# A change to a kernel

A Trainium2 kernel in raw Bass. Each change is traced through the code before it is run; then its result is given, and at the end why.

## The inputs

From the reference program:

~~~python
kernel_name = 'mk_flamingo_gated_d1_seqx_r4_f73c15'
~~~

The reference program's inputs, by name, type and shape:

~~~text
x: float32 [64, 128, 256]
ctx_768: float32 [64, 128, 192]
g_xattn: float32 [1]
g_ffn: float32 [1]
L0_xattn_wq: float32 [256, 256]
L0_xattn_bq: float32 [256]
L0_xattn_wk: float32 [192, 256]
L0_xattn_bk: float32 [256]
L0_xattn_wv: float32 [192, 256]
L0_xattn_bv: float32 [256]
L0_xattn_wo: float32 [256, 256]
L0_xattn_bo: float32 [256]
L0_ffn_router_w: float32 [32, 256]
L0_ffn_router_b: float32 [32]
L0_ffn_weights1: float32 [32, 256, 64]
L0_ffn_bias1: float32 [32, 64]
L0_ffn_weights2: float32 [32, 64, 256]
L0_ffn_bias2: float32 [32, 256]
~~~

## The kernel

This version passes the check below. Parts that the changes do not touch are left out, as marked.

~~~python
import concourse.bass as bass
from concourse import mybir
from concourse.alu_op_type import AluOpType as ALU
from contextlib import ExitStack
F32, F16, BF16 = mybir.dt.float32, mybir.dt.float16, mybir.dt.bfloat16
U32, I32 = mybir.dt.uint32, mybir.dt.int32
ACT = mybir.ActivationFunctionType
X = mybir.AxisListType.X
P = 128
BATCHES, D, DC = 64, 256, 192
HEADS, DH = 16, 16
E, H = 32, 64
GB = 4
GROUPS = BATCHES // GB
GT = GB * P
TOKENS = BATCHES * P
KT = D // P
HP = HEADS // 2
STACK = 3 * DH
# ... lines 20 to 23 left out
VW = DH + 2
WS = 8.0
# ... lines 26 to 38 left out
SLICE = E // GROUPS
class Group:
    def __init__(self, off):
        self.off = off
        self.par, self.tri = off % 2, off % 3
    def plus(self, d):
        return Group(self.off + d)
    def real(self):
        return 0 <= self.off < GROUPS
    def count(self, per, k=0):
        return self.off * per + k
    def halved(self, per, k=0):
        return (self.off // 2) * per + k
    def thirds(self, per, k=0):
        return (self.off // 3) * per + k
def wait(eng, sem, value):
    if isinstance(value, int) and value <= 0:
        return
    eng.wait_ge(sem, value)
def build(nc, x, ctx_t, g2, wq, bq, wk, bk, wv, bv, wo, bo, rw, rb, w1, b1, w2, b2, out):
    es = ExitStack()
    with es:
# ... lines 61 to 79 left out
        wq_s = sb("wq_s", [P, 2, KT, D], F16)
        wk_s = sb("wk_s", [P, 2, 2, D], F16)
        wv_s = sb("wv_s", [P, 2, 2, D], F16)
        wo_s = sb("wo_s", [P, 2, KT, D], F16)
        rw_s = sb("rw_s", [P, 2, KT, E], F16)
        rb_b = sb("rb_b", [P, E])
        bqk = sb("bqk", [P, 2, KT])
        bqk8 = sb("bqk8", [P, 2, KT])
        bvc = sb("bvc", [P, KT])
        gbias = sb("gbias", [P, D])
        gate = sb("gate", [P, 2])
        tg = sb("tg", [P, 2])
        b1c = sb("b1c", [P, E])
        b2hl = sb("b2hl", [E, 2, D], F16)
        w1s = sb("w1s", [P, 2, E * KT * P], F16)
        w2s = sb("w2s", [P, 2, E * D], F16)
        w1r = sb("w1r", [P, SLICE * KT * H])
        w2r = sb("w2r", [P, SLICE * D])
# ... lines 98 to 102 left out
        st1 = sb("st1", [P, GB, 6])
        mv1 = sb("mv1", [P, GB, 2])
# ... lines 105 to 128 left out
        wraw = xn2
        wraw2 = xres
        ot_flat = ot[:].rearrange("p a n -> p (a n)")
        bvb = ot_flat[:, 0:KT * P].rearrange("p (k n) -> p k n", k=KT)
        bo_b = ot_flat[:, 2 * P:2 * P + D]
        b2raw = ot_flat[0:E, 4 * P:4 * P + D]
        rw_raw = ot_flat[:, 6 * P:6 * P + KT * E].rearrange("p (k e) -> p k e", k=KT)
# ... lines 136 to 154 left out
        carry_v = sb("carry_v", [P, 4])
# ... lines 156 to 163 left out
        trow = w1r[0:1, 0:2 * P].bitcast(U32).rearrange("p (a b) -> p a b", a=2)
# ... lines 165 to 174 left out
        hs = ks[:].rearrange("p a k t -> p (a k t)")[:, 0:2 * P].rearrange("p (g t) -> p g t", g=2)
        S = [pb("S0"), pb("S1")]
# ... lines 177 to 183 stand in the diff
        s_ready s_max mt_ready m_done st_ready exp_done av_ready av_out o_ready nrm_r nrm_done at_ready
        at_hi at_lo xb_done y_ready x2_done ln2_st ln2_mv ln2_sm xn2_done x2t_ready x2t_hi x2t_lo
        lg_ready lg_done route hot_done rk_ready rk_read rk_link pos_done ids_done
        ew_r8 ew_hi ew_lo
        t_link p_rows t_cols t_tr t_rows
        f_norm f_t f_hi f_lo f_h f_hs f_hr f_hlo f_y f_yr f_out f_carry""".split()
        s_ = {n: sem(n) for n in names}
        x_in = [sem("x_in0"), sem("x_in1")]
        y_in = [sem("y_in0"), sem("y_in1")]
        xr_in = [sem("xr_in0"), sem("xr_in1")]
        ew_in = sem("ew_in")
# ... lines 195 to 216 left out
        def tiles_schedule(eng, fstep, lead, experts=(), scale=1):
            words, held = {}, {}
            def tiles(t):
                def get(d):
# ... lines 221 to 223 left out
                    if d in experts and j not in held:
                        held[j] = eng.snap(((words[j // PACK] >> (5 * (j % PACK))) & (E - 1)) * scale)
                    return (j, j % NG, j // NG, held.get(j))
                return get
            for t in range(-lead, TILES + 4):
                if experts and 0 <= t < TILES and t % PACK == 0:
                    words[t // PACK] = load_row(eng, 0, t // PACK, 1, E ** PACK - 1)[0]
# ... lines 231 to 238 stand in the diff
                wait(sp, s_["xn_done"], a.count(1))
                sp.dma_start(xin[:, :, :],
                             x[a.count(GB):a.count(GB, GB), :, :].rearrange("b p n -> p b n")).then_inc(x_in[a.par], 16)
                wait(sp, s_["y_hi"], a.count(3))
# ... lines 243 to 258 stand in the diff
            for buf in range(3):
                for t in range(KT):
                    sp.dma_start(kstk[64 * t + STACK:64 * t + STACK + 1, buf, :, :],
                                 ms_row[:].unsqueeze(1).to_broadcast([1, HP, GT])).then_inc(s_["row_in"], 16)
            sp.wait_ge(s_["row_in"], 16 * 6)
            def send_max(n1):
                if n1.real():
                    wait(sp, s_["m_done"], n1.count(1, 1))
                    for half in range(2):
                        sp.dma_start(qstk[64 * half + STACK:64 * half + STACK + 1, n1.tri, :, :],
                                     mrow[HP * half:HP * half + HP, :]).then_inc(m_in[n1.par], 16)
            def step(s):
                a, n1, g = s.plus(3), s.plus(1), s
                if s.off > -4:
                    load_x(s.plus(4))
                if a.real():
                    for t in range(KT):
                        wait(sp, s_["q_hi"], a.count(2, t + 1))
                        sp.dma_start(q_image[a.par, t, 1].rearrange("d j n -> j d n"), qs[:, 0, t, :]
                                     ).then_inc(q_out, 16)
                    for t in range(KT):
                        wait(sp, s_["q_lo"], a.count(2, t + 1))
                        sp.dma_start(q_image[a.par, t, 0].rearrange("d j n -> j d n"), qs[:, 1, t, :]
                                     ).then_inc(q_out, 16)
                    for t in range(KT):
                        wait(sp, s_["k_hi"], a.count(2, t + 1))
                        sp.dma_start(k_image[a.par, t, 0].rearrange("d j n -> j d n"), ks[:, 0, t, :]
                                     ).then_inc(k_out, 16)
                    for t in range(KT):
# ... lines 288 to 297 stand in the diff
                        for t in range(KT):
                            rows_of = 64 * t
# ... lines 300 to 305 left out
                    stack(qstk[:, a.tri, :, :], q_image[a.par], 1)
                    wait(sp, k_out, a.count(64, 64))
                    stack(kstk[:, a.tri, :, :], k_image[a.par], 0)
                if n1.real():
# ... lines 310 to 315 stand in the diff
            for n in range(2):
                sp.dma_start(b2s[n:n + 1, :], b2hl[:, n, :]).then_inc(s_["b2_rows"], 16)
# ... lines 318 to 351 left out
        def _(pool):
# ... lines 353 to 385 left out
            g_.affine_select(out=ident[:], in_=ident[:], compare_op=ALU.not_equal, fill=1.0, base=0,
                             pattern=[[1, P]], channel_multiplier=-1).then_inc(s_["pool_set"], 1)
            pool.wait_ge(s_["pool_set"], 1)
            def norm_scale(mv, st, ve, rs, nm, shift, k0):
                link = s_[st]
                g_.tensor_tensor(ve, mv[:, :, 1], eps_c[:], ALU.add).then_inc(link, 1)
# ... lines 392 to 394 left out
                g_.tensor_tensor(nm, mv[:, :, 0], rs, ALU.mult).then_inc(link, 1)
                wait(pool, link, k0(3))
                g_.tensor_tensor(shift, nm, minus[:], ALU.mult).then_inc(link, 1)
                wait(pool, link, k0(4))
            def step(s):
                nxt, a, p, g, f, r = s.plus(4), s.plus(3), s.plus(2), s, s.plus(-1), s.plus(-2)
                if a.real():
                    wait(pool, y_in[a.par], a.halved(16, 16))
                    wait(pool, s_["v_ready"], a.count(2))
                    wait(pool, s_["k_ready"], a.count(2))
                    zeros = zero_e[:, 0:1].to_broadcast([P, GT])
                    g_.tensor_tensor(ys[:, 0, :], yin[:, 0, :], zeros, ALU.add).then_inc(s_["y_t"], 1)
                    g_.tensor_tensor(ys[:, 2, :], yin[:, 1, :], zeros, ALU.add).then_inc(s_["y_t"], 1)
                    wait(pool, s_["y_t"], a.count(2, 2))
                    g_.tensor_tensor(ys[:, 1, :], yin[:, 0, :], ys[:, 0, :], ALU.subtract).then_inc(s_["y_hi"], 1)
                    wait(pool, s_["y_hi"], a.count(3, 1))
                    sent = a.plus(-6)
                    if sent.real():
# ... lines 413 to 428 stand in the diff
                    g_.tensor_tensor(ids[:], ids[:], group_c[:], ALU.add).then_inc(s_["ids_done"], 1)
                    norm_scale(mv2, "ln2_sm", ve2[:], x2[:, f.par, :, D], nm2[:], x2[:, f.par, :, D + 1], lambda k: f.count(4, k))
                    wait(pool, s_["ids_done"], f.count(2, 1))
                    g_.tensor_tensor(x2[:, f.par, :, D + 2].bitcast(I32), ids[:], zero_ids[:], ALU.add).then_inc(s_["ids_done"], 1)
                    wait(pool, s_["x2t_ready"], f.count(2))
                    carry(4 + s.par)
                    for b in range(GB):
                        last = g_.tensor_scalar(xn2[:, b, :], x2[:, f.par, b, 0:D], x2[:, f.par, b, D:D + 1],
                                                x2[:, f.par, b, D + 1:D + 2], ALU.mult, ALU.add)
                    last.then_inc(s_["xn2_done"], 1)
                if g.real():
                    wait(pool, xr_in[g.par], g.halved(16, 16))
                    if g.off == 0:
                        pool.wait_ge(s_["gb_done"], 1)
                    g_.tensor_tensor(xres[:, :, :], xres[:, :, :],
                                     gbias[:].unsqueeze(1).to_broadcast([P, GB, D]), ALU.add).then_inc(s_["xb_done"], 1)
                if r.real():
                    wait(pool, s_["pos_done"], r.count(1, 1))
                    carry(2 + s.par)
# ... lines 448 to 453 stand in the diff
                    wait(pool, s_["xt_ready"], nxt.count(2))
                    carry(s.par)
                    for b in range(GB):
                        last = g_.tensor_scalar(xn[:, b, :], xin[:, b, :], rs1[:, b:b + 1], ve1[:, b:b + 1],
                                                ALU.mult, ALU.add)
                    last.then_inc(s_["xn_done"], 1)
# ... lines 460 to 473 left out
        def _(act):
            a_ = nc.scalar
# ... lines 476 to 508 stand in the diff
                a_.activation(pt[:, c % NPT, :], ST[c % 2][:], ACT.Exp,
                              scale=0.25 / (WS * WS)).then_inc(s_["exp_done"], 1)
            def attn_out(g, b):
                act.wait_ge(s_["av_ready"], g.count(CHUNKS, 4 * b + 4))
                wait(act, s_["at_ready"], g.count(2))
                a_.copy(ot[:, b, :], AV[b % 2][:]).then_inc(s_["av_out"], 1)
            def max_row(n1):
                act.wait_ge(s_["mt_ready"], n1.count(1, 1))
                prev = n1.plus(-1)
                if prev.real():
                    wait(act, m_in[prev.par], prev.halved(32, 32))
                a_.activation(mrow[:, :], M[1][0:HEADS, :], ACT.Copy, scale=-1.0 / MS).then_inc(s_["m_done"], 1)
            def expert_raw(a):
                act.wait_ge(ew_in, a.count(32, 32))
                a_.activation(w1r[:], w1r[:], ACT.Copy, scale=WS).then_inc(s_["ew_r8"], 1)
                a_.activation(w2r[:], w2r[:], ACT.Copy, scale=WS).then_inc(s_["ew_r8"], 1)
            def expert_hi(a):
                act.wait_ge(s_["ew_r8"], a.count(2, 2))
                a_.copy(w1s[:, 0, a.count(SLICE * KT * P):a.count(SLICE * KT * P, SLICE * KT * P)].rearrange("p (c u n) -> p c u n", u=2, n=H),
                        w1r[:].rearrange("p (c n) -> p c n", n=H).unsqueeze(2).to_broadcast([P, SLICE * KT, 2, H])
                        ).then_inc(s_["ew_hi"], 1)
                a_.copy(w2s[:, 0, a.count(SLICE * D):a.count(SLICE * D, SLICE * D)], w2r[:]).then_inc(s_["ew_hi"], 1)
            def xt_hi(a, t):
                act.wait_ge(s_["xt_ready"], a.count(2, t + 1))
                wait(act, s_["y_ready"], a.count(2, -6))
                a_.copy(xt[:, 0, t, :], M[t][:]).then_inc(s_["xt_hi"], 1)
            def q_hi(a, t):
                act.wait_ge(s_["q_ready"], a.count(2, t + 1))
                wait(act, q_out, a.count(64))
                a_.activation(qs[:, 0, t, :], M[t][:], ACT.Identity, bias=bqk8[:, 0, t:t + 1]).then_inc(s_["q_hi"], 1)
            def k_hi(a, t):
                act.wait_ge(s_["k_ready"], a.count(2, t + 1))
                wait(act, k_out, a.count(64))
                a_.activation(ks[:, 0, t, :], M[t][:], ACT.Identity, bias=bqk8[:, 1, t:t + 1]).then_inc(s_["k_hi"], 1)
            def x2_whole(a, f, n, t):
                act.wait_ge(s_["x2t_ready"], f.count(2, n + 1))
                act.wait_ge(s_["y_ready"], f.count(2, 2))
                if a.real():
# ... lines 547 to 553 stand in the diff
                        if c % 4 == 2 and c > 4:
                            attn_out(g, c // 4 - 1)
                    if a.real() and c in XN_AT:
                        xt_hi(a, XN_AT[c])
                    if a.real() and c in Q_AT:
# ... lines 559 to 564 stand in the diff
                    attn_out(g, 3)
                if n1.real():
                    max_row(n1)
                if g.real():
# ... lines 569 to 572 left out
                    for t in range(KT):
                        act.wait_ge(s_["at_ready"], g.count(2, t + 1))
                        a_.copy(at[:, 0, t, :], S[t][:]).then_inc(s_["at_hi"], 1)
                if a.real():
                    for t in range(2):
                        act.wait_ge(s_["v_ready"], a.count(2, t + 1))
                        wait(act, s_["av_ready"], a.count(CHUNKS, -2 * CHUNKS))
                        heads = 2 * HEADS * VW
# ... lines 581 to 589 stand in the diff
                j, n, lap, e = t
                act.wait_ge(s_["f_t"], j + 1)
                wait(act, s_["f_h"], j + (-1))
                a_.copy(gx[:, n % 2, 0, :, :], S[n % 2][:, 0:D].rearrange("p (k t) -> p k t", k=KT)).then_inc(s_["f_hi"], 1)
            def hidden(t):
# ... lines 595 to 597 left out
                a_.activation(hs[:, n % 2, :], ST[n % 2][:, 0:P], ACT.Relu, bias=b1c[:, bass.ds(e, 1)],
                              scale=1.0 / WS).then_inc(s_["f_hs"], 1)
                a_.activation(hr[H:P, n % 2, :], ST[n % 2][H:P, 0:P], ACT.Relu, bias=b1c[H:P, bass.ds(e, 1)],
                              scale=1.0 / WS).then_inc(s_["f_hr"], 1)
            def relu_out(t):
# ... lines 603 to 605 left out
                a_.activation(yr[:, n % 2, :], AV[n % 2][:, 0:D], ACT.Relu, scale=1.0 / WS).then_inc(s_["f_yr"], 1)
# ... lines 607 to 611 left out
            tiles_schedule(act, fstep, lead=0, experts=(-2,))
        @block.vector
# ... lines 614 to 638 stand in the diff
                wait(dve, s_[st_sem], g.count(GB, GB))
# ... lines 640 to 645 stand in the diff
                    wait(dve, s_["mt_ready"], n1.count(1))
                b, cc = c // 4, c % 4
                v_.reduce_max(mx[:, b, CH * cc:CH * cc + CH], S[(c + 1) % 2][:].rearrange("p (h t) -> p h t", h=CH), X
                              ).then_inc(s_["s_max"], 1)
            def rank_post(r, n):
                link = s_["rk_link"]
                if n == 0:
                    dve.wait_ge(s_["rk_ready"], r.count(1, 1))
                    v_.tensor_tensor(posn[:], M[0][:, 0:GB * E].rearrange("p (b e) -> p b e", b=GB),
                                     run[:].unsqueeze(1).to_broadcast([P, GB, E]), ALU.add).then_inc(link, 1)
                    dve.wait_ge(link, r.count(3, 1))
                    v_.tensor_tensor(run[:], M[0][:, GB * E:GB * E + E], run[:], ALU.add).then_inc(s_["rk_read"], 1)
                    v_.tensor_tensor(posn[:], posn[:], hot[:], ALU.mult).then_inc(link, 1)
# ... lines 659 to 661 left out
                if n == 2:
                    dve.wait_ge(link, r.count(3, 3))
                    pr = r.plus(-1)
                    if pr.real():
                        wait(dve, scat[pr.par], pr.halved(16 * GB, 16 * GB))
                    v_.tensor_copy(posi[:], pos[:]).then_inc(s_["pos_done"], 1)
                    dve.wait_ge(s_["rk_read"], r.count(1, 1))
            def lo_part(dst, src, hi, ready, n, done, bias=None):
                dve.wait_ge(s_[ready], n)
                if bias is None:
                    v_.tensor_tensor(dst, src, hi, ALU.subtract).then_inc(s_[done], 1)
                else:
                    v_.scalar_tensor_tensor(out=dst, in0=src, scalar=bias, in1=hi, op0=ALU.add,
                                            op1=ALU.subtract).then_inc(s_[done], 1)
# ... lines 676 to 680 left out
            def route(r, n):
# ... lines 682 to 689 left out
                if n == 2:
                    dve.wait_ge(link, r.count(5, 2))
                    v_.tensor_tensor(pick[:], pick[:], ranks_e, ALU.mult).then_inc(link, 1)
# ... lines 693 to 695 left out
                if n == 4:
                    dve.wait_ge(link, r.count(5, 4))
                    v_.tensor_tensor(hot[:], ranks_e, first[:].unsqueeze(2).to_broadcast([P, GB, E]),
                                     ALU.is_equal).then_inc(link, 1)
                if n == 5:
                    dve.wait_ge(link, r.count(5, 5))
                    v_.tensor_tensor(hots[:], hot[:], sign_e[:].unsqueeze(1).to_broadcast([P, GB, E]), ALU.mult
                                     ).then_inc(s_["hot_done"], 1)
            def step(s):
                nxt, a, n1, g, f, r = s.plus(4), s.plus(3), s.plus(1), s, s.plus(-1), s.plus(-2)
                for c in range(CHUNKS):
                    if n1.real():
                        max_chunk(n1, c)
                    if f.real() and 1 <= c <= GB:
                        v_.bn_stats(st2[:, c - 1, :], x2[:, f.par, c - 1, 0:D]).then_inc(s_["ln2_st"], 1)
                    if f.real() and c == GB + 1:
                        wait(dve, s_["xn2_done"], f.count(1))
                        stats_2(st2, mv2, "ln2_st", "ln2_mv", f, 1)
# ... lines 714 to 719 left out
                        t = Q_AT[c - 1]
                        lo_part(qs[:, 1, t, :], M[t][:], qs[:, 0, t, :], "q_hi", a.count(2, t + 1), "q_lo", bqk8[:, 0, t:t + 1])
# ... lines 722 to 738 stand in the diff
                        for b in part:
                            dve.wait_ge(s_["o_ready"], g.count(4, b + 1))
                            v_.reciprocal(rec[:, b, :], banks[b][:, :, DH]).then_inc(s_["nrm_r"], 1)
                        for b in part:
                            dve.wait_ge(s_["nrm_r"], g.count(4, b + 1))
                            v_.tensor_tensor(an[:, b, :].rearrange("p (h d) -> p h d", d=DH), banks[b][:, :, 0:DH],
                                             rec[:, b, :].unsqueeze(2).to_broadcast([P, HEADS, DH]), ALU.mult
# ... lines 746 to 751 left out
                if g.real():
                    dve.wait_ge(s_["xb_done"], g.count(1, 1))
                    pg = g.plus(-2)
                    if pg.real():
                        wait(dve, scat[pg.par], pg.halved(16 * GB, 16 * GB))
                    for t in range(2):
                        dve.wait_ge(s_["y_ready"], g.count(2, t + 1))
                        v_.scalar_tensor_tensor(out=x2[:, g.par, 2 * t:2 * t + 2, 0:D],
                                                in0=M[t][:].rearrange("p (b n) -> p b n", b=2), scalar=1.0 / WS,
                                                in1=xres[:, 2 * t:2 * t + 2, :], op0=ALU.mult, op1=ALU.add
# ... lines 762 to 805 left out
            def normed(t):
# ... lines 807 to 809 left out
                v_.tensor_scalar(gn[:, n % 2, :], gt[:, n, 0:D], gt[:, n, D:D + 1], gt[:, n, D + 1:D + 2],
                                 ALU.mult, ALU.add).then_inc(s_["f_norm"], 1)
            def moved_lo(t):
                j, n, lap, e = t
                dve.wait_ge(s_["f_hi"], j + 1)
                v_.tensor_tensor(gx[:, n % 2, 1, :, :], S[n % 2][:, 0:D].rearrange("p (k t) -> p k t", k=KT),
                                 gx[:, n % 2, 0, :, :], ALU.subtract).then_inc(s_["f_lo"], 1)
            def hidden_lo(t):
                j, n, lap, e = t
                dve.wait_ge(s_["f_hr"], j + 1)
                v_.tensor_tensor(hs[H:P, n % 2, :], hr[H:P, n % 2, :], hs[H:P, n % 2, :], ALU.subtract
                                 ).then_inc(s_["f_hlo"], 1)
            def finish(t):
# ... lines 823 to 825 left out
                v_.scalar_tensor_tensor(out=yo[n], in0=yr[:, n % 2, :], scalar=tg[:, 1:2], in1=gt[:, n, 0:D],
                                        op0=ALU.mult, op1=ALU.add)
# ... lines 828 to 832 left out
                        stage(t)
            tiles_schedule(dve, fstep, lead=1)
# ... lines 835 to 848 stand in the diff
                    wait(pe, s_["at_lo"], n1.count(2, -2))
                if c >= 2:
                    pe.wait_ge(s_["s_max"], n1.count(CHUNKS, c - 1))
            def scores_t_wait(g, c):
                if c == 0:
                    pe.wait_ge(m_in[g.par], g.halved(32, 32))
                    nv = g.plus(2)
# ... lines 856 to 858 left out
            def score_pairs(n1, g, c):
# ... lines 860 to 866 left out
                for i in range(CH):
                    cols = slice(i * P, (i + 1) * P)
                    if n1.real():
                        row, hp = 64 * (cs // 2), CH * (cs % 2) + i
                        last = t_.matmul(S[(c + 1) % 2][:, cols], qstk[row:row + STACK, n1.tri, hp, tok],
                                         kstk[row:row + STACK, n1.tri, hp, tok], start=True, stop=True)
                        if i == CH - 1:
                            last.then_inc(s_["s_ready"], 1)
                    if g.real():
                        row, hp = 64 * (ct // 2), CH * (ct % 2) + i
                        last = t_.matmul(ST[c % 2][:, cols], kstk[row:row + STACK + 1, g.tri, hp, tok],
# ... lines 878 to 880 left out
            def times_v(g, c):
# ... lines 882 to 888 left out
                for i in range(CH):
                    h = (b * HEADS + CH * cc + i) * VW
                    last = t_.matmul(AV[b % 2][32 * i:32 * i + VW, cc * P:(cc + 1) * P], v[:, g.tri, h:h + VW],
                                     pt[:, c % NPT, i * P:(i + 1) * P], start=True, stop=True)
                last.then_inc(s_["av_ready"], 1)
            def max_t(n1, a, f):
# ... lines 895 to 899 left out
                for b in range(GB):
                    last = t_.transpose(M[1][0:HEADS, b * P:(b + 1) * P], mx[:, b, :], ident[:])
                last.then_inc(s_["mt_ready"], 1)
            def normed_t(a, n1, f, t):
# ... lines 904 to 910 left out
                for b in range(GB):
                    last = t_.transpose(M[t][:, b * P:(b + 1) * P], xn[:, b, t * P:(t + 1) * P], ident[:])
# ... lines 913 to 925 left out
            def x2_t(a, f, r, t):
# ... lines 927 to 934 left out
                for b in range(GB):
                    last = t_.transpose(M[t][:, b * P:(b + 1) * P], xn2[:, b, t * P:(t + 1) * P], ident[:])
                last.then_inc(s_["x2t_ready"], 1)
            def ranks(r, a):
# ... lines 939 to 947 left out
                for b in range(GB):
                    last = t_.matmul(M[0][:, GB * E:GB * E + E], ones[:], oh[:, b * E:(b + 1) * E],
# ... lines 950 to 953 left out
            def split_matmul(bank, pairs):
                for n, (w, m) in enumerate(pairs):
                    last = t_.matmul(bank, w, m, start=(n == 0), stop=(n == len(pairs) - 1))
                return last
            THREE = ((0, 0), (1, 0), (0, 1))
            def step(s):
# ... lines 960 to 975 left out
                def heads_back(b):
                    pe.wait_ge(s_["av_out"], g.count(4, b + 1))
                    bank = (S[0], S[1], AV[0], AV[1])[b]
                    for cc in range(4):
                        last = t_.transpose(bank[:, cc * P:(cc + 1) * P], ot[:, b, cc * P:(cc + 1) * P], ident[:])
                    last.then_inc(s_["o_ready"], 1)
                def values(b):
                    tok = slice(b * P, (b + 1) * P)
                    last = split_matmul(ST[b // 2][:, (b % 2) * D:(b % 2) * D + D],
                                        [(ys[:, j, tok], wv_s[:, i, t, :]) for i, t, j in
                                         ((0, 0, 0), (1, 0, 0), (0, 0, 1), (0, 1, 2), (1, 1, 2))])
                    if b % 2:
                        last.then_inc(s_["v_ready"], 1)
                if a.real():
                    if g.real():
                        pe.wait_ge(s_["exp_done"], g.count(CHUNKS, CHUNKS))
                    elif p.real():
# ... lines 993 to 998 stand in the diff
                    wait(pe, s_["s_max"], CHUNKS * GROUPS if not n1.real() else n1.count(CHUNKS, CHUNKS))
                    heads_back(0)
# ... lines 1001 to 1006 left out
                if f.real():
                    pe.wait_ge(s_["x2t_lo"], f.count(2, 2))
                    for b in range(GB):
                        tok = slice(b * P, (b + 1) * P)
                        last = split_matmul(M[0][:, b * E:(b + 1) * E],
                                            [(x2t[:, i, t, tok], rw_s[:, j, t, :]) for t in range(KT) for i, j in THREE])
                    last.then_inc(s_["lg_ready"], 1)
                if g.real():
                    pe.wait_ge(s_["nrm_done"], g.count(4, 4))
                    for t in range(KT):
                        for b in range(GB):
                            last = t_.transpose(S[t][:, b * P:(b + 1) * P], an[:, b, t * P:(t + 1) * P], ident[:])
                        last.then_inc(s_["at_ready"], 1)
                if a.real():
                    values(3)
                if g.real():
                    if f.real():
                        pe.wait_ge(s_["lg_done"], f.count(1, 1))
                    elif a.real():
                        pe.wait_ge(s_["k_lo"], a.count(2, 2))
                    if n1.real():
                        pe.wait_ge(s_["m_done"], n1.count(1, 1))
                    for t in range(KT):
                        pe.wait_ge(s_["at_lo"], g.count(2, t + 1))
                        for b in range(GB):
                            tok = slice(b * P, (b + 1) * P)
                            for n, (i, j) in enumerate(THREE):
                                last = t_.matmul(M[b // 2][:, (b % 2) * D:(b % 2) * D + D], at[:, i, t, tok], wo_s[:, j, t, :],
                                                 start=(t == 0 and n == 0 and b % 2 == 0),
                                                 stop=(t == KT - 1 and n == 2 and b % 2 == 1))
                            if t == KT - 1 and b % 2:
                                last.then_inc(s_["y_ready"], 1)
            schedule(step)
            pe.wait_ge(s_["t_cols"], 1)
            for n in range(2):
                last = t_.transpose(M[0][0:1, n * P:(n + 1) * P], eidx[:, n:n + 1], ident[:])
            last.then_inc(s_["t_tr"], 1)
            pe.wait_ge(s_["t_rows"], 1)
            pe.wait_ge(s_["ew_lo"], 2 * GROUPS)
            pe.wait_ge(s_["ew_hi"], 2 * GROUPS)
            pe.wait_ge(s_["b2_rows"], 32)
            def moved(t):
# ... lines 1049 to 1051 left out
                for k in range(KT):
                    last = t_.transpose(S[n % 2][:, k * P:(k + 1) * P], gn[:, n % 2, k * P:(k + 1) * P], ident[:])
# ... lines 1054 to 1079 left out
def kernel(x, ctx_768, g_xattn, g_ffn, L0_xattn_wq, L0_xattn_bq, L0_xattn_wk, L0_xattn_bk, L0_xattn_wv, L0_xattn_bv,
# ... lines 1081 to 1092 left out
    w1 = np.asarray(L0_ffn_weights1)
    w2 = np.asarray(L0_ffn_weights2)
# ... lines 1095 to 1119 left out
~~~

## The check

Each version is built for the chip and then run in the instruction-level simulator with its race detector on. The run must end, and the outputs must be finite and agree with the reference within bounds. A version can fail by a data race, a semaphore race, a deadlock, NaN or inf, wrong values, a read of memory that it has not written, or a refusal by the build. The simulator fills memory that was never written with NaN and refuses most reads of bytes that still belong to an earlier tile.

## Change 1, to the kernel above

~~~diff
--- before.py
+++ after.py
@@ -177,7 +177,7 @@
         ST = [pb("ST0"), pb("ST1")]
         AV = [pb("AV0"), pb("AV1")]
         M = [pb("M0"), pb("M1")]
-        names = """consts w_in w_in2 w_raw8 w_hi w_lo g_in tanh_done bias_in bv_wide bvwo_ready
+        names = """consts w_in w_in2 bqk_in w_raw8 w_hi w_lo g_in tanh_done bias_in bv_wide bvwo_ready
         gb_a gb_done row_in pool_set av_set b2_hi b2_lo b2_rows
         ln1_st ln1_mv ln1_sm xn_done y_hi y_t xt_ready xt_hi xt_lo q_ready q_hi q_lo k_ready k_hi k_lo
         v_ready v_done
@@ -231,8 +231,6 @@
                 fstep(tiles(t))
         @block.sync
         def _(sp):
-            sp.dma_start(wraw[:, 0:2, :], wq.rearrange("(t p) n -> p t n", p=P)).then_inc(s_["w_in"], 16)
-            sp.dma_start(wraw[:, 2:4, :], wk.rearrange("(t p) n -> p t n", p=P)).then_inc(s_["w_in"], 16)
             def load_x(a):
                 if not a.real():
                     return
@@ -243,16 +241,15 @@
                 sp.dma_start(yin[:, :, :],
                              ctx_t[:, a.count(GT):a.count(GT, GT)].rearrange("(t p) n -> p t n", p=P)).then_inc(y_in[a.par], 16)
             load_x(Group(0))
-            sp.dma_start(gate[:, :], g2.partition_broadcast(P)).then_inc(s_["g_in"], 16)
-            sp.dma_start(bqk[:, 0, :], bq).then_inc(s_["bias_in"], 16)
-            sp.dma_start(bqk[:, 1, :], bk).then_inc(s_["bias_in"], 16)
+            sp.dma_start(bqk[:, 0, :], bq).then_inc(s_["bqk_in"], 16)
+            sp.dma_start(bqk[:, 1, :], bk).then_inc(s_["bqk_in"], 16)
+            sp.dma_start(wraw2[:, 0:2, :], wv.rearrange("(t p) n -> p t n", p=P)).then_inc(s_["w_in2"], 16)
             sp.dma_start(bvc[:, :], bv).then_inc(s_["bias_in"], 16)
             sp.dma_start(bo_b[:, :], bo.partition_broadcast(P)).then_inc(s_["bias_in"], 16)
             sp.dma_start(b1c[:, :], b1).then_inc(s_["bias_in"], 16)
             sp.dma_start(b2raw[:, :], b2).then_inc(s_["bias_in"], 16)
             sp.dma_start(rw_raw[:, :, :], rw.rearrange("(t p) n -> p t n", p=P)).then_inc(s_["bias_in"], 16)
             sp.dma_start(rb_b[:, :], rb.partition_broadcast(P)).then_inc(s_["bias_in"], 16)
-            sp.dma_start(wraw2[:, 0:2, :], wv.rearrange("(t p) n -> p t n", p=P)).then_inc(s_["w_in2"], 16)
             sp.dma_start(wraw2[:, 2:4, :], wo.rearrange("(t p) n -> p t n", p=P)).then_inc(s_["w_in2"], 16)
             sp.wait_ge(s_["pool_set"], 1)
             sp.dma_start(rows[PADS:PADS + P, :], pad[:, :]).then_inc(pad_out, 16)
@@ -288,10 +285,6 @@
                         wait(sp, s_["k_lo"], a.count(2, t + 1))
                         sp.dma_start(k_image[a.par, t, 1].rearrange("d j n -> j d n"), ks[:, 1, t, :]
                                      ).then_inc(k_out, 16)
-                    wait(sp, s_["ew_r8"], a.count(2))
-                    wait(sp, s_["ew_lo"], a.count(2))
-                    sp.dma_start(w1r[:, :], w1[:, a.count(SLICE * KT * H):a.count(SLICE * KT * H, SLICE * KT * H)]).then_inc(ew_in, 16)
-                    sp.dma_start(w2r[:, :], w2[:, a.count(SLICE * D):a.count(SLICE * D, SLICE * D)]).then_inc(ew_in, 16)
                 send_max(n1)
                 if a.real():
                     def stack(dst, src, first):
@@ -310,6 +303,11 @@
                     wait(sp, s_["x2_done"], n1.count(2))
                     sp.dma_start(xres[:, :, :],
                                  x[n1.count(GB):n1.count(GB, GB), :, :].rearrange("b p n -> p b n")).then_inc(xr_in[n1.par], 16)
+                if a.real():
+                    wait(sp, s_["ew_r8"], a.count(2))
+                    wait(sp, s_["ew_lo"], a.count(2))
+                    sp.dma_start(w1r[:, :], w1[:, a.count(SLICE * KT * H):a.count(SLICE * KT * H, SLICE * KT * H)]).then_inc(ew_in, 16)
+                    sp.dma_start(w2r[:, :], w2[:, a.count(SLICE * D):a.count(SLICE * D, SLICE * D)]).then_inc(ew_in, 16)
             schedule(step)
             sp.wait_ge(s_["b2_lo"], 1)
             sp.wait_ge(s_["st_ready"], CHUNKS * GROUPS)
@@ -413,16 +411,6 @@
                         wait(pool, scat[sent.par], sent.halved(16 * GB, 16 * GB))
                     g_.tensor_tensor(ys[H:P, 2, :], yin[H:P, 1, :], ys[H:P, 2, :], ALU.subtract).then_inc(s_["y_hi"], 2)
                     wait(pool, s_["y_hi"], a.count(3, 3))
-                if p.real():
-                    wait(pool, s_["ew_hi"], p.count(2, 2))
-                    o1, c1 = p.count(SLICE * KT * P), SLICE * KT * P
-                    g_.tensor_tensor(w1s[:, 1, o1:o1 + c1].rearrange("p (c u n) -> p c u n", u=2, n=H),
-                                     w1r[:].rearrange("p (c n) -> p c n", n=H).unsqueeze(2).to_broadcast([P, SLICE * KT, 2, H]),
-                                     w1s[:, 0, o1:o1 + c1].rearrange("p (c u n) -> p c u n", u=2, n=H),
-                                     ALU.subtract).then_inc(s_["ew_lo"], 1)
-                    o2, c2 = p.count(SLICE * D), SLICE * D
-                    g_.tensor_tensor(w2s[:, 1, o2:o2 + c2], w2r[:], w2s[:, 0, o2:o2 + c2],
-                                     ALU.subtract).then_inc(s_["ew_lo"], 1)
                 if f.real():
                     wait(pool, s_["ln2_mv"], f.count(GB, GB))
                     wait(pool, s_["ids_done"], f.count(2))
@@ -448,6 +436,16 @@
                     for b in range(GB):
                         g_.indirect_dma_start(out=rows[:, :], out_offset=bass.IndirectOffsetOnAxis(ap=posi[:, b:b + 1], axis=0),
                                               in_=x2[:, r.par, b, :], in_offset=None).then_inc(scat[r.par], 16)
+                if p.real():
+                    wait(pool, s_["ew_hi"], p.count(2, 2))
+                    o1, c1 = p.count(SLICE * KT * P), SLICE * KT * P
+                    g_.tensor_tensor(w1s[:, 1, o1:o1 + c1].rearrange("p (c u n) -> p c u n", u=2, n=H),
+                                     w1r[:].rearrange("p (c n) -> p c n", n=H).unsqueeze(2).to_broadcast([P, SLICE * KT, 2, H]),
+                                     w1s[:, 0, o1:o1 + c1].rearrange("p (c u n) -> p c u n", u=2, n=H),
+                                     ALU.subtract).then_inc(s_["ew_lo"], 1)
+                    o2, c2 = p.count(SLICE * D), SLICE * D
+                    g_.tensor_tensor(w2s[:, 1, o2:o2 + c2], w2r[:], w2s[:, 0, o2:o2 + c2],
+                                     ALU.subtract).then_inc(s_["ew_lo"], 1)
                 if nxt.real():
                     wait(pool, s_["ln1_mv"], nxt.count(GB, GB))
                     norm_scale(mv1, "ln1_sm", ve1[:], rs1[:], nm1[:], ve1[:], lambda k: nxt.count(4, k))
@@ -476,33 +474,39 @@
             def scaled(raw):
                 for t in range(2):
                     a_.activation(raw[:, t, :], raw[:, t, :], ACT.Copy, scale=WS).then_inc(s_["w_raw8"], 1)
-            act.wait_ge(s_["g_in"], 16)
-            a_.activation(tg[:], gate[:], ACT.Tanh).then_inc(s_["tanh_done"], 1)
+            act.dma_start(wraw[:, 0:2, :], wq.rearrange("(t p) n -> p t n", p=P)).then_inc(s_["w_in"], 16)
+            act.dma_start(wraw[:, 2:4, :], wk.rearrange("(t p) n -> p t n", p=P)).then_inc(s_["w_in"], 16)
+            act.dma_start(gate[:, :], g2.partition_broadcast(P)).then_inc(s_["g_in"], 16)
             act.wait_ge(s_["w_in"], 32)
             scaled(wraw[:, 0:2, :])
             scaled(wraw[:, 2:4, :])
             act.wait_ge(s_["w_raw8"], 4)
             a_.copy(wq_s[:, 0, :, :], wraw[:, 0:2, :]).then_inc(s_["w_hi"], 1)
             a_.copy(wk_s[:, 0, :, :], wraw[:, 2:4, :]).then_inc(s_["w_hi"], 1)
-            act.wait_ge(s_["bias_in"], 16 * 8)
+            act.wait_ge(s_["bqk_in"], 32)
             a_.activation(bqk8[:], bqk[:], ACT.Copy, scale=WS).then_inc(s_["w_hi"], 1)
-            a_.activation(b2raw[:], b2raw[:], ACT.Copy, scale=WS).then_inc(s_["w_hi"], 1)
-            a_.activation(rw_raw[:], rw_raw[:], ACT.Copy, scale=WS).then_inc(s_["w_hi"], 1)
-            act.wait_ge(s_["w_hi"], 5)
-            a_.copy(b2hl[:, 0, :], b2raw[:]).then_inc(s_["b2_hi"], 1)
-            a_.copy(rw_s[:, 0, :, :], rw_raw[:]).then_inc(s_["b2_hi"], 1)
-            a_.copy(bvb[:], bvc[:].unsqueeze(2).to_broadcast([P, KT, P])).then_inc(s_["bv_wide"], 1)
-            act.wait_ge(s_["w_in2"], 32)
+            act.wait_ge(s_["w_hi"], 3)
+            act.wait_ge(s_["w_in2"], 16)
             scaled(wraw2[:, 0:2, :])
             act.wait_ge(s_["w_raw8"], 6)
             a_.copy(wv_s[:, 0, :, :], wraw2[:, 0:2, :]).then_inc(s_["w_hi"], 1)
-            act.wait_ge(s_["bvwo_ready"], 1)
-            act.wait_ge(s_["tanh_done"], 1)
-            a_.activation(wraw2[:, 2:4, :], wraw2[:, 2:4, :], ACT.Copy, scale=WS).then_inc(s_["w_raw8"], 1)
-            act.wait_ge(s_["w_raw8"], 7)
-            a_.activation(wraw2[:, 2:4, :], wraw2[:, 2:4, :], ACT.Identity, scale=tg[:, 0:1]).then_inc(s_["w_raw8"], 1)
-            act.wait_ge(s_["w_raw8"], 8)
-            a_.copy(wo_s[:, 0, :, :], wraw2[:, 2:4, :]).then_inc(s_["w_hi"], 1)
+            def late_weights():
+                act.wait_ge(s_["g_in"], 16)
+                a_.activation(tg[:], gate[:], ACT.Tanh).then_inc(s_["tanh_done"], 1)
+                act.wait_ge(s_["bias_in"], 16 * 6)
+                a_.copy(bvb[:], bvc[:].unsqueeze(2).to_broadcast([P, KT, P])).then_inc(s_["bv_wide"], 1)
+                a_.activation(b2raw[:], b2raw[:], ACT.Copy, scale=WS).then_inc(s_["w_hi"], 1)
+                a_.activation(rw_raw[:], rw_raw[:], ACT.Copy, scale=WS).then_inc(s_["w_hi"], 1)
+                act.wait_ge(s_["w_hi"], 6)
+                a_.copy(b2hl[:, 0, :], b2raw[:]).then_inc(s_["b2_hi"], 1)
+                a_.copy(rw_s[:, 0, :, :], rw_raw[:]).then_inc(s_["b2_hi"], 1)
+                act.wait_ge(s_["bvwo_ready"], 1)
+                act.wait_ge(s_["tanh_done"], 1)
+                a_.activation(wraw2[:, 2:4, :], wraw2[:, 2:4, :], ACT.Copy, scale=WS).then_inc(s_["w_raw8"], 1)
+                act.wait_ge(s_["w_raw8"], 7)
+                a_.activation(wraw2[:, 2:4, :], wraw2[:, 2:4, :], ACT.Identity, scale=tg[:, 0:1]).then_inc(s_["w_raw8"], 1)
+                act.wait_ge(s_["w_raw8"], 8)
+                a_.copy(wo_s[:, 0, :, :], wraw2[:, 2:4, :]).then_inc(s_["w_hi"], 1)
             def exp_chunk(g, c):
                 act.wait_ge(s_["st_ready"], g.count(CHUNKS, c + 1))
                 wait(act, s_["av_ready"], g.count(CHUNKS, c + 1 - NPT))
@@ -547,7 +551,7 @@
                     act.wait_ge(s_["q_ready"], a.count(2, 2))
                 a_.copy(x2t[:, 0, t, :], M[t][:]).then_inc(s_["x2t_hi"], 1)
             def step(s):
-                a, n1, g, f = s.plus(3), s.plus(1), s, s.plus(-1)
+                a, p, n1, g, f = s.plus(3), s.plus(2), s.plus(1), s, s.plus(-1)
                 for c in range(CHUNKS):
                     if g.real():
                         exp_chunk(g, c)
@@ -559,6 +563,10 @@
                         q_hi(a, Q_AT[c])
                     if a.real() and c in K_AT:
                         k_hi(a, K_AT[c])
+                    if p.real() and c == 9:
+                        expert_raw(p)
+                    if p.real() and c == 10:
+                        expert_hi(p)
                     if f.real() and c in X2_AT:
                         x2_whole(a, f, 1 - X2_AT[c], X2_AT[c])
                 if g.real():
@@ -581,9 +589,8 @@
                         vv = v[:, a.tri, t * heads:t * heads + heads].rearrange("p (h d) -> p h d", d=VW)[:, :, 0:DH]
                         a_.activation(vv, ST[t][:].rearrange("p (h d) -> p h d", d=DH), ACT.Copy,
                                       scale=1.0 / WS).then_inc(s_["v_done"], 1)
-                if a.real():
-                    expert_raw(a)
-                    expert_hi(a)
+                if s.off == -3:
+                    late_weights()
             schedule(step)
             act.wait_ge(s_["t_rows"], 1)
             def moved_hi(t):
@@ -614,25 +621,27 @@
         def _(dve):
             v_ = nc.vector
             def carry(site):
-                v_.tensor_copy(carry_v[:, site:site + 1], tg[:, 0:1])
+                v_.memset(carry_v[:, site:site + 1], 0.0)
             v_.memset(AV[0][:], 0.0)
             v_.memset(AV[1][:], 0.0).then_inc(s_["av_set"], 1)
-            dve.wait_ge(s_["w_hi"], 2)
-            v_.tensor_tensor(wq_s[:, 1, :, :], wraw[:, 0:2, :], wq_s[:, 0, :, :], ALU.subtract).then_inc(s_["w_lo"], 1)
-            v_.tensor_tensor(wk_s[:, 1, :, :], wraw[:, 2:4, :], wk_s[:, 0, :, :], ALU.subtract).then_inc(s_["w_lo"], 1)
-            dve.wait_ge(s_["b2_hi"], 2)
-            v_.tensor_tensor(b2hl[:, 1, :], b2raw[:], b2hl[:, 0, :], ALU.subtract).then_inc(s_["b2_lo"], 1)
-            v_.tensor_tensor(rw_s[:, 1, :, :], rw_raw[:], rw_s[:, 0, :, :], ALU.subtract).then_inc(s_["w_lo"], 1)
-            dve.wait_ge(s_["w_hi"], 6)
-            v_.tensor_tensor(wv_s[:, 1, :, :], wraw2[:, 0:2, :], wv_s[:, 0, :, :], ALU.subtract).then_inc(s_["w_lo"], 1)
-            dve.wait_ge(s_["bvwo_ready"], 1)
-            v_.tensor_tensor(gbias[:], AV[0][:, 0:D], bo_b[:], ALU.add).then_inc(s_["gb_a"], 1)
-            dve.wait_ge(s_["gb_a"], 1)
-            dve.wait_ge(s_["tanh_done"], 1)
-            v_.tensor_scalar(gbias[:], gbias[:], tg[:, 0:1], None, ALU.mult).then_inc(s_["gb_done"], 1)
-            dve.wait_ge(s_["w_hi"], 7)
-            v_.tensor_tensor(wo_s[:, 1, :, :], wraw2[:, 2:4, :], wo_s[:, 0, :, :], ALU.subtract).then_inc(s_["w_lo"], 1)
-            dve.wait_ge(s_["pool_set"], 1)
+            def early_weights():
+                dve.wait_ge(s_["w_hi"], 2)
+                v_.tensor_tensor(wq_s[:, 1, :, :], wraw[:, 0:2, :], wq_s[:, 0, :, :], ALU.subtract).then_inc(s_["w_lo"], 1)
+                v_.tensor_tensor(wk_s[:, 1, :, :], wraw[:, 2:4, :], wk_s[:, 0, :, :], ALU.subtract).then_inc(s_["w_lo"], 1)
+                dve.wait_ge(s_["w_hi"], 4)
+                v_.tensor_tensor(wv_s[:, 1, :, :], wraw2[:, 0:2, :], wv_s[:, 0, :, :], ALU.subtract).then_inc(s_["w_lo"], 1)
+                dve.wait_ge(s_["pool_set"], 1)
+            def late_weights():
+                dve.wait_ge(s_["b2_hi"], 2)
+                v_.tensor_tensor(b2hl[:, 1, :], b2raw[:], b2hl[:, 0, :], ALU.subtract).then_inc(s_["b2_lo"], 1)
+                v_.tensor_tensor(rw_s[:, 1, :, :], rw_raw[:], rw_s[:, 0, :, :], ALU.subtract).then_inc(s_["w_lo"], 1)
+                dve.wait_ge(s_["bvwo_ready"], 1)
+                v_.tensor_tensor(gbias[:], AV[0][:, 0:D], bo_b[:], ALU.add).then_inc(s_["gb_a"], 1)
+                dve.wait_ge(s_["gb_a"], 1)
+                dve.wait_ge(s_["tanh_done"], 1)
+                v_.tensor_scalar(gbias[:], gbias[:], tg[:, 0:1], None, ALU.mult).then_inc(s_["gb_done"], 1)
+                dve.wait_ge(s_["w_hi"], 7)
+                v_.tensor_tensor(wo_s[:, 1, :, :], wraw2[:, 2:4, :], wo_s[:, 0, :, :], ALU.subtract).then_inc(s_["w_lo"], 1)
             def x_stats(b):
                 v_.bn_stats(st1[:, b, :], xin[:, b, :]).then_inc(s_["ln1_st"], 1)
             def stats_2(st, mv, st_sem, mv_sem, g, k):
@@ -640,6 +649,12 @@
                 carry(2 * k + g.par)
                 for b in range(GB):
                     v_.bn_aggr(mv[:, b, :], st[:, b, :]).then_inc(s_[mv_sem], 1)
+            def next_stats(nxt):
+                dve.wait_ge(x_in[nxt.par], nxt.halved(16, 16))
+                wait(dve, s_["xn_done"], nxt.count(1))
+                for b in range(GB):
+                    x_stats(b)
+                stats_2(st1, mv1, "ln1_st", "ln1_mv", nxt, 0)
             def max_chunk(n1, c):
                 dve.wait_ge(s_["s_ready"], n1.count(CHUNKS, c + 1))
                 if c == 0:
@@ -722,17 +737,20 @@
                     if a.real() and c - 1 in K_AT:
                         t = K_AT[c - 1]
                         lo_part(ks[:, 1, t, :], M[t][:], ks[:, 0, t, :], "k_hi", a.count(2, t + 1), "k_lo", bqk8[:, 1, t:t + 1])
+                    if nxt.real() and a.real() and not n1.real() and c == 7:
+                        next_stats(nxt)
                     if r.real() and 0 < c - RANKS_AT < 4:
                         rank_post(r, c - RANKS_AT - 1)
                     if f.real() and c - 1 in X2_AT:
                         t = X2_AT[c - 1]
                         lo_part(x2t[:, 1, t, :], M[t][:], x2t[:, 0, t, :], "x2t_hi", f.count(2, 2 - t), "x2t_lo")
-                if nxt.real():
-                    dve.wait_ge(x_in[nxt.par], nxt.halved(16, 16))
-                    wait(dve, s_["xn_done"], nxt.count(1))
-                    for b in range(GB):
-                        x_stats(b)
-                    stats_2(st1, mv1, "ln1_st", "ln1_mv", nxt, 0)
+                if nxt.real() and n1.real():
+                    next_stats(nxt)
+                if s.off == -4:
+                    next_stats(nxt)
+                    early_weights()
+                if s.off == -3:
+                    late_weights()
                 if g.real():
                     banks = [bank[:].rearrange("p (h d) -> p h d", d=32) for bank in (S[0], S[1], AV[0], AV[1])]
                     for part in ((0, 1, 2), (3,)):
@@ -835,14 +853,15 @@
         @block.tensor
         def _(pe):
             t_ = nc.tensor
-            pe.wait_ge(s_["av_set"], 1)
-            pe.wait_ge(s_["bv_wide"], 1)
-            pe.wait_ge(s_["w_in2"], 32)
-            for t in range(KT):
-                last = t_.matmul(AV[0][:, 0:D], bvb[:, t, :], wraw2[:, 2 + t, :], start=(t == 0), stop=(t == KT - 1))
-            last.then_inc(s_["bvwo_ready"], 1)
             pe.wait_ge(s_["pool_set"], 1)
-            pe.wait_ge(s_["w_lo"], 5)
+            pe.wait_ge(s_["w_lo"], 3)
+            def late_weights():
+                pe.wait_ge(s_["av_set"], 1)
+                pe.wait_ge(s_["bv_wide"], 1)
+                pe.wait_ge(s_["w_in2"], 32)
+                for t in range(KT):
+                    last = t_.matmul(AV[0][:, 0:D], bvb[:, t, :], wraw2[:, 2 + t, :], start=(t == 0), stop=(t == KT - 1))
+                last.then_inc(s_["bvwo_ready"], 1)
             def scores_wait(n1, c):
                 if c == 0:
                     pe.wait_ge(stk[n1.tri], n1.thirds(128, 128))
@@ -993,6 +1012,11 @@
                         wait(pe, s_["v_done"], p.count(2, 2))
                     values(0)
                     values(1)
+                if s.off == -3:
+                    late_weights()
+                if s.off == -2:
+                    pe.wait_ge(s_["w_lo"], 5)
+                    pe.wait_ge(s_["gb_a"], 1)
                 if n1.real():
                     max_t(n1, a, f)
                 if g.real():
~~~

### Trace

1. Hunks in diff order.
   - Names: adds `bqk_in`.
   - SP prologue: the wq, wk and gate loads leave the SP queue. bq and bk count on `bqk_in`. The wv load moves ahead of bvc and the wo load stays last, both on `w_in2`.
   - SP step: the w1r/w2r loads move to the end of the step.
   - Pool: the expert lo parts move below the scatter.
   - ACT prologue: issues wq, wk and gate loads, has new `w_hi` numbering, waits `w_in2` at 16, and defines `late_weights`.
   - ACT step: expert work moves to chunks 9 and 10 for `p`; `late_weights` goes at the end of step -3.
   - DVE: `carry` becomes a memset; weights split into early and late; `next_stats` is placed in three spots.
   - PE: the prologue waits `w_lo` 3; `late_weights` uses AV[0] in step -3; step -2 waits `w_lo` 5 and `gb_a`.

2. `bqk_in`: it is declared in `names`, and the list is turned into semaphores by `s_ = {n: sem(n) for n in names}`. Two DMAs of 16 give 32, and ACT waits 32 before `bqk8`. Full count, so no partial meaning. `bias_in` is now incremented by bvc, bo_b, b1c, b2raw, rw_raw and rb_b: six, and `act.wait_ge(s_["bias_in"], 16 * 6)` wants 96. Both close.

3. `w_in`: the two loads on the ACT queue give 32 and ACT waits 32, the full total. `g_in`: one DMA, waited at 16. ACT is an HWDGE issuer, so plain loads there are legal.

4. `w_in2`: SP issues `wraw2[:, 0:2, :]` from wv with `.then_inc(s_["w_in2"], 16)`, then six bias loads, then `wraw2[:, 2:4, :]` from wo with the same increment. Between them no `sp.wait_ge` is printed; the next is `pool_set`, after the wo load. ACT now has `act.wait_ge(s_["w_in2"], 16)`, then `scaled(wraw2[:, 0:2, :])`. Can 16 mean anything other than "wv landed"? The final total is 32. The Trainium skill's DMA page says each participating engine posts its own +1, that completion is not FIFO per issuing engine, and that two DMAs in flight on one semaphore can pass a wait before the earlier has landed. With 8 from wv and 8 from wo, the value is 16 while half of wv is missing. Queue order does not close this. The old code waited 32 here. The wait can be met by different increments: a semaphore race, with a data race on `wraw2[:, 0:2, :]` behind it.

5. Does another wait on ACT order it? Before it ACT waits `w_in` 32, `w_raw8` 4, `bqk_in` 32 and `w_hi` 3. None of these involves the wv DMA, and nothing holds back the wo DMA until the wait has passed. The suspicion stands.

6. `w_hi` numbering: wq, wk give 2; bqk8 3; wv 4; b2raw and rw_raw 6; wo 7. DVE waits 2, 4 and 7; ACT waits 3 and 6. One engine increments, so these agree. `w_lo`: wq, wk, wv give 3, rw 4, wo 5; PE waits 3 and then 5. Closed.

7. Late weights on PE against ACT, step s = -3, a = Group(0). PE order: `values(0)`, `values(1)`, which brings `v_ready` to 1, then `late_weights()`, which does `pe.wait_ge(s_["bv_wide"], 1)`. `values(3)` is printed later in the same step, and brings `v_ready` to 2. On ACT, `bv_wide` is incremented only inside its own `late_weights`, called after the loop `act.wait_ge(s_["v_ready"], a.count(2, t + 1))` for t = 0, 1, that is values 1 and 2. Is there another source for `v_ready` = 2? Only `if b % 2: last.then_inc(s_["v_ready"], 1)`: b = 1 and b = 3. Lines 1001 to 1006 are not printed, but `values(3)` itself stands after the late block. So ACT waits for `values(3)`, PE waits for `bv_wide`: a cycle at step -3, given that `schedule` walks the steps on each engine in order.

8. DVE at step -3 calls `late_weights`, waiting `b2_hi` 2 from ACT's late block, so it joins the cycle. `early_weights` comes in step -4, after `next_stats` for Group(0), whose `x_in` load is issued by SP. PE's initial wait `w_lo` 3 is therefore met.

9. Expert loads: SP at a loads w1r after `ew_r8` and `ew_lo` reach a.count(2). ACT `expert_raw(p)` one step later waits `ew_in` p.count(32, 32), 32 for Group(0). Both loads of a group are counted together, and the next pair waits on `ew_lo` of the former group. `expert_hi` waits `ew_r8` count(2, 2). Pool waits `ew_hi` count(2, 2). The counts match at groups 0, 7 and 15.

10. `carry` memset: `carry_v` is fp32 with no `tg` read, so `tg` need not be early. This is legal on VectorE.

11. Weighing. Two faults stand. The `w_in2` wait at 16 is on ACT's prologue, ahead of any step, and its ambiguity holds irrespective of timing, since nothing orders the wo increments after it. The `bv_wide`/`v_ready` cycle is certain too, but is reached only at step -3, after that wait has been executed. With the race detector on, the ambiguous wait should be reported first; if it is tolerated, the run would hang.

Verdict before the run: it fails with a semaphore race (chance of passing: 3 in 100).

### Result

The version failed with a semaphore race.

~~~text
SemaphoreRace: Activation (I-2947) waits for semaphore $102 w_in2 >= 16, which can be met by SP (I-56) (incremented it to 16) and also by SP (I-63) (incremented it to 32): on hardware the wait may pass after either.
~~~

## Trying a fix

Step 4 found it: `$102 w_in2 >= 16` on Activation cannot tell SP's wv load (I-56) from its wo load (I-63). Each load needs its own count, so wv can still be used early. Step 7's `bv_wide`/`v_ready` cycle needs PE's `late_weights()` placed after `values(3)`.

~~~diff
--- before.py
+++ after.py
@@ -178,5 +178,5 @@
         AV = [pb("AV0"), pb("AV1")]
         M = [pb("M0"), pb("M1")]
-        names = """consts w_in w_in2 bqk_in w_raw8 w_hi w_lo g_in tanh_done bias_in bv_wide bvwo_ready
+        names = """consts w_in w_in2 wv_in bqk_in w_raw8 w_hi w_lo g_in tanh_done bias_in bv_wide bvwo_ready
         gb_a gb_done row_in pool_set av_set b2_hi b2_lo b2_rows
         ln1_st ln1_mv ln1_sm xn_done y_hi y_t xt_ready xt_hi xt_lo q_ready q_hi q_lo k_ready k_hi k_lo
@@ -244,5 +244,5 @@
             sp.dma_start(bqk[:, 0, :], bq).then_inc(s_["bqk_in"], 16)
             sp.dma_start(bqk[:, 1, :], bk).then_inc(s_["bqk_in"], 16)
-            sp.dma_start(wraw2[:, 0:2, :], wv.rearrange("(t p) n -> p t n", p=P)).then_inc(s_["w_in2"], 16)
+            sp.dma_start(wraw2[:, 0:2, :], wv.rearrange("(t p) n -> p t n", p=P)).then_inc(s_["wv_in"], 16)
             sp.dma_start(bvc[:, :], bv).then_inc(s_["bias_in"], 16)
             sp.dma_start(bo_b[:, :], bo.partition_broadcast(P)).then_inc(s_["bias_in"], 16)
@@ -487,5 +487,5 @@
             a_.activation(bqk8[:], bqk[:], ACT.Copy, scale=WS).then_inc(s_["w_hi"], 1)
             act.wait_ge(s_["w_hi"], 3)
-            act.wait_ge(s_["w_in2"], 16)
+            act.wait_ge(s_["wv_in"], 16)
             scaled(wraw2[:, 0:2, :])
             act.wait_ge(s_["w_raw8"], 6)
@@ -859,5 +859,5 @@
                 pe.wait_ge(s_["av_set"], 1)
                 pe.wait_ge(s_["bv_wide"], 1)
-                pe.wait_ge(s_["w_in2"], 32)
+                pe.wait_ge(s_["w_in2"], 16)
                 for t in range(KT):
                     last = t_.matmul(AV[0][:, 0:D], bvb[:, t, :], wraw2[:, 2 + t, :], start=(t == 0), stop=(t == KT - 1))
@@ -1013,6 +1013,4 @@
                     values(0)
                     values(1)
-                if s.off == -3:
-                    late_weights()
                 if s.off == -2:
                     pe.wait_ge(s_["w_lo"], 5)
@@ -1044,4 +1042,6 @@
                 if a.real():
                     values(3)
+                if s.off == -3:
+                    late_weights()
                 if g.real():
                     if f.real():
~~~

Each semaphore now counts one DMA to its full 16. ACT scales the wo half only after `bvwo_ready`, which follows PE's wait on wo. At step -3, `values(3)` releases ACT, ACT raises `bv_wide`, and PE then multiplies; `gb_a` still guards AV[0] at step -2. The risks are one more semaphore, a reader of `w_in2` in a left-out line, and a further fault in the moved expert or statistics work; these look smaller than the two cured. Chance of passing: 79 in 100.

The patched version passed the check.

The run confirms that the two edits together end the semaphore race and complete the simulated run; the patched version was not run on a chip. The patch cures both faults, though no run tested the call's move alone. ACT still works on wv without waiting for wo. It gives up only the earlier place of PE's bias product, now behind `values(3)`, and takes one more semaphore. No other printed place needs the same repair.

## Why change 1 failed

The rule comes from the Trainium skill's DMA page: each participating engine posts its own +1, so two DMAs in flight on one semaphore can satisfy a wait before the earlier has landed. Before the change ACT waited for 32, the full total, which has one meaning. The change made it 16, and the wo load's increments are ordered neither after that wait nor after the wv load's increments. On a chip `scaled(wraw2[:, 0:2, :])` could work on bytes not yet loaded; by that page the harm is real, though not run.

The trace in hindsight. The forecast was right. Step 4 decided it, and step 5 excluded other ordering; the message confirms the ambiguous wait. The cycle of step 7 did not show in the failing version's run, which reported the race. The passing run does not test it either, because the patched version's PE calls `late_weights()` after `values(3)`; it rests on the printed lines. Step 7 noted that part of the PE step is left out and took the order of `schedule` as given. Step 8 says that DVE joins the cycle; DVE would only be held behind it, since neither of the two waits that form the cycle is on DVE.

To carry over. When a wait asks for less than the total of a semaphore that several DMAs raise, check that every increment it does not count is ordered after the wait or after the increments that it counts; and when a block is moved into a step, check that its waits are not met only by work that itself needs something placed after the block, on this engine or through another.
